# Second feed-forward phase: residual update split between VectorE and GpSimd, with ScalarE normalisation and buffer-release waits rearranged

A Trainium2 kernel in raw Bass, reviewed for correctness before it was run.

## The reference

~~~python
import numpy as np
import jax
import jax.numpy as jnp
def _softmax(x, axis=-1):
    return jax.nn.softmax(x, axis=axis)
def _gelu(x):
    return jax.nn.gelu(x, approximate=True)
def _silu(x):
    return jax.nn.silu(x)
def _sigmoid(x):
    return jax.nn.sigmoid(x)
def _layernorm(x, axis=-1, eps=1e-05):
    m = jnp.mean(x, axis=axis, keepdims=True)
    v = jnp.var(x, axis=axis, keepdims=True)
    return (x - m) / jnp.sqrt(v + eps)
def _scatter_add(tgt, idx, src, axis=0):
    return tgt.at[idx].add(src)
def _segment_sum(src, seg, n):
    return jax.ops.segment_sum(src, seg, n)
kernel_name = 'mk_macaron_d1_jaxref_r8_d34b66'
def setup_inputs(seed: int=0):
    np.random.seed(seed)
    _w = jnp.asarray
    def _L0_attn_setup():
        import jax, jax.numpy as jnp
        import numpy as np
        from jax import lax
        H, KVH, D, CHUNK = (32, 8, 128, 128)
        ROPE_THETA = 10000.0
        RMS_EPS = 1e-05
        def _rope_tables(L):
            inv_freq = 1.0 / ROPE_THETA ** (jnp.arange(0, D, 2, dtype=jnp.float32) / D)
            ang = jnp.arange(L, dtype=jnp.float32)[:, None] * inv_freq
            cos = jnp.concatenate([jnp.cos(ang), jnp.cos(ang)], axis=-1)[:, None, :]
            sin = jnp.concatenate([jnp.sin(ang), jnp.sin(ang)], axis=-1)[:, None, :]
            return (cos, sin)
        def _apply_rope(x, cos, sin):
            half = D // 2
            rot = jnp.concatenate([-x[..., half:], x[..., :half]], axis=-1)
            return x * cos + rot * sin
        key = jax.random.key(seed)
        ks = jax.random.split(key, 10)
        B, L, HID = (1, 512, 512)
        s = lambda fan: 1.0 / np.sqrt(fan)
        return {'hidden_states': jax.random.normal(ks[0], (B, L, HID), jnp.float32), 'Wq': jax.random.normal(ks[1], (H * D, HID), jnp.float32) * s(HID), 'Wk': jax.random.normal(ks[2], (KVH * D, HID), jnp.float32) * s(HID), 'Wv': jax.random.normal(ks[3], (KVH * D, HID), jnp.float32) * s(HID), 'Wo': jax.random.normal(ks[4], (HID, H * D), jnp.float32) * s(H * D), 'Wg': jax.random.normal(ks[5], (H * D, HID), jnp.float32) * (s(HID) * 2 ** (-2.5)), 'Win': jax.random.normal(ks[6], (H, HID), jnp.float32) * s(HID), 'dt_bias': jnp.zeros((H,), jnp.float32), 'A_log_bias': jnp.log(jax.random.uniform(ks[7], (H,), jnp.float32, 1.0, 16.0)), 'gnorm_w': jnp.ones((D,), jnp.float32)}
    _L0_attn_in = _L0_attn_setup()
    def _L0_ffn_setup():
        import jax, jax.numpy as jnp
        import numpy as np
        K_TOP = 8
        key = jax.random.key(seed)
        k1, k2, k3 = jax.random.split(key, 3)
        B, S, H, E = (4, 512, 512, 64)
        hidden_states = jax.random.normal(k1, (B, S, H), dtype=jnp.float32)
        router_weight = jax.random.normal(k2, (E, H), dtype=jnp.float32)
        router_bias = jnp.zeros((E,), dtype=jnp.float32)
        expert_bias = jax.random.normal(k3, (E, H), dtype=jnp.float32) * 0.1
        return {'hidden_states': hidden_states, 'router_weight': router_weight, 'router_bias': router_bias, 'expert_bias': expert_bias}
    _L0_ffn_in = _L0_ffn_setup()
    _d = {'L0_attn_hidden_states': _L0_attn_in['hidden_states'], 'L0_attn_Wq': _L0_attn_in['Wq'], 'L0_attn_Wk': _L0_attn_in['Wk'], 'L0_attn_Wv': _L0_attn_in['Wv'], 'L0_attn_Wo': _L0_attn_in['Wo'], 'L0_attn_Wg': _L0_attn_in['Wg'], 'L0_attn_Win': _L0_attn_in['Win'], 'L0_attn_dt_bias': _L0_attn_in['dt_bias'], 'L0_attn_A_log_bias': _L0_attn_in['A_log_bias'], 'L0_attn_gnorm_w': _L0_attn_in['gnorm_w'], 'L0_ffn_router_weight': _L0_ffn_in['router_weight'], 'L0_ffn_router_bias': _L0_ffn_in['router_bias'], 'L0_ffn_expert_bias': _L0_ffn_in['expert_bias']}
    _x0 = _d['L0_attn_hidden_states']
    _d['L0_attn_hidden_states'] = jax.random.normal(jax.random.fold_in(jax.random.key(seed), 1), (1, 2048, 512), dtype=_x0.dtype)
    del _x0
    return _d
def reference(L0_attn_hidden_states, L0_attn_Wq, L0_attn_Wk, L0_attn_Wv, L0_attn_Wo, L0_attn_Wg, L0_attn_Win, L0_attn_dt_bias, L0_attn_A_log_bias, L0_attn_gnorm_w, L0_ffn_router_weight, L0_ffn_router_bias, L0_ffn_expert_bias):
    def _L0_attn_ref(hidden_states, Wq, Wk, Wv, Wo, Wg, Win, dt_bias, A_log_bias, gnorm_w):
        import jax, jax.numpy as jnp
        import numpy as np
        from jax import lax
        H, KVH, D, CHUNK = (32, 8, 128, 128)
        ROPE_THETA = 10000.0
        RMS_EPS = 1e-05
        def _rope_tables(L):
            inv_freq = 1.0 / ROPE_THETA ** (jnp.arange(0, D, 2, dtype=jnp.float32) / D)
            ang = jnp.arange(L, dtype=jnp.float32)[:, None] * inv_freq
            cos = jnp.concatenate([jnp.cos(ang), jnp.cos(ang)], axis=-1)[:, None, :]
            sin = jnp.concatenate([jnp.sin(ang), jnp.sin(ang)], axis=-1)[:, None, :]
            return (cos, sin)
        def _apply_rope(x, cos, sin):
            half = D // 2
            rot = jnp.concatenate([-x[..., half:], x[..., :half]], axis=-1)
            return x * cos + rot * sin
        B, L, HID = hidden_states.shape
        NC = L // CHUNK
        q = (hidden_states @ Wq.T).reshape(B, L, H, D)
        k = (hidden_states @ Wk.T).reshape(B, L, KVH, D)
        v = (hidden_states @ Wv.T).reshape(B, L, KVH, D)
        cos, sin = _rope_tables(L)
        q = _apply_rope(q, cos, sin)
        k = _apply_rope(k, cos, sin)
        k = jnp.repeat(k, H // KVH, axis=2)
        v = jnp.repeat(v, H // KVH, axis=2)
        dt = jax.nn.softplus(hidden_states @ Win.T + dt_bias)
        A = -jnp.exp(A_log_bias)
        g = dt * A
        def chunked(t):
            return t.transpose(0, 2, 1, 3).reshape(B, H, NC, CHUNK, D)
        qc, kc = (chunked(q), chunked(k))
        xc = chunked(v * dt[..., None])
        gc = g.transpose(0, 2, 1).reshape(B, H, NC, CHUNK)
        G = jnp.cumsum(gc, axis=-1)
        scores = jnp.einsum('bhnid,bhnjd->bhnij', qc, kc)
        idx = jnp.arange(CHUNK)
        causal = idx[:, None] >= idx[None, :]
        decay = jnp.where(causal, jnp.exp(G[..., :, None] - G[..., None, :]), 0.0)
        y_intra = jnp.einsum('bhnij,bhnjd->bhnid', scores * decay, xc)
        Glast = G[..., -1:]
        k_dec = kc * jnp.exp(Glast - G)[..., None]
        cstates = jnp.einsum('bhnjd,bhnje->bhnde', k_dec, xc)
        chunk_decay = jnp.exp(G[..., -1])
        def step(state, inp):
            dec, cs = inp
            return (state * dec + cs, state)
        init = jnp.zeros((B, H, D, D), hidden_states.dtype)
        _, prev = lax.scan(step, init, (chunk_decay.transpose(2, 0, 1)[..., None, None], cstates.transpose(2, 0, 1, 3, 4)))
        prev = prev.transpose(1, 2, 0, 3, 4)
        y_inter = jnp.einsum('bhnid,bhnde->bhnie', qc * jnp.exp(G)[..., None], prev)
        y = (y_intra + y_inter).reshape(B, H, L, D).transpose(0, 2, 1, 3)
        rms = jnp.sqrt(jnp.mean(jnp.square(y), axis=-1, keepdims=True) + RMS_EPS)
        y = y / rms * gnorm_w
        gate = (hidden_states @ Wg.T).reshape(B, L, H, D)
        y = y * (gate * jax.nn.sigmoid(gate))
        return y.reshape(B, L, H * D) @ Wo.T
    def _L0_ffn_ref(hidden_states, router_weight, router_bias, expert_bias):
        import jax, jax.numpy as jnp
        import numpy as np
        K_TOP = 8
        B, S, H = hidden_states.shape
        E = router_weight.shape[0]
        T = B * S
        flat = hidden_states.reshape(T, H)
        logits = jnp.einsum('th,eh->te', flat, router_weight) + router_bias
        scores = jax.nn.softmax(logits, axis=-1)
        topk_w, topk_idx = jax.lax.top_k(scores, K_TOP)
        w_sum = topk_w.sum(axis=-1, keepdims=True)
        w_dense = jnp.zeros((T, E), dtype=scores.dtype).at[jnp.arange(T)[:, None], topk_idx].add(topk_w)
        bias_mix = jnp.einsum('te,eh->th', w_dense, expert_bias)
        out = flat * w_sum + bias_mix
        return out.reshape(B, S, H)
    x = L0_attn_hidden_states
    x = x + 0.5 * _L0_ffn_ref(_layernorm(x, axis=-1), L0_ffn_router_weight, L0_ffn_router_bias, L0_ffn_expert_bias)
    x = x + _L0_attn_ref(_layernorm(x, axis=-1), L0_attn_Wq, L0_attn_Wk, L0_attn_Wv, L0_attn_Wo, L0_attn_Wg, L0_attn_Win, L0_attn_dt_bias, L0_attn_A_log_bias, L0_attn_gnorm_w)
    x = x + 0.5 * _L0_ffn_ref(_layernorm(x, axis=-1), L0_ffn_router_weight, L0_ffn_router_bias, L0_ffn_expert_bias)
    return x
_drawn_inputs = setup_inputs
def setup_inputs(seed=0):
    import zlib
    import numpy as np
    out = dict(_drawn_inputs(seed))
    spreads = {'L0_attn_dt_bias': (0.0, 0.8),
     'L0_attn_gnorm_w': (1.0, 0.6),
     'L0_ffn_router_bias': (0.0, 0.8)}
    factors = {'L0_attn_Win': 2.755, 'L0_attn_A_log_bias': 3.496}
    for name, (base, spread) in spreads.items():
        noise = np.random.default_rng([zlib.crc32(name.encode()), seed]).standard_normal(out[name].shape)
        drawn = base * np.exp(spread * noise) if base else spread * noise
        out[name] = jnp.asarray(drawn.astype(out[name].dtype))
    for name, factor in factors.items():
        out[name] = (out[name] * factor).astype(out[name].dtype)
    return out
~~~

## The kernel before

This version passed the check below.

Parts that the change does not touch are left out, as marked.

~~~python
from contextlib import ExitStack
import numpy as np
import concourse.bass as bass
from concourse import mybir
F32 = mybir.dt.float32
BF16 = mybir.dt.bfloat16
ALU = mybir.AluOpType
ACT = mybir.ActivationFunctionType
AX = mybir.AxisListType
P = 128
HID = 512
KT = HID // P
H, KVH = 32, 8
G = H // KVH
L = 2048
NCH = L // P
BLK = 4
TB = BLK * P
NB = L // TB
NE = 64
TOPK = 8
EPS = 1e-5
GW = G * P
NPIECE = 2 + 3 * G
PK, PQ, PV_, PG, PO = 0, 1, 1 + G, 2 + G, 2 + 2 * G
NFILL = 2 + 2 * G
FILLS = {0: {"A": 0, "B": 1, "C": 2}, 1: {"A": 3, "B": 4, "C": 5}, 2: {"A": 6, "B": 7}, 3: {"A": 8, "C": 9}}
EARLY = {10: (0, 1), 11: (3, 4), 12: (6,), 13: (8,)}
MID = {10: (2,), 11: (5,), 12: (7,), 13: (9,)}
N_EARLY = sum(len(i) for i in EARLY.values())
FIRST = len(FILLS[0])
# ... lines 32 to 58 left out
def build(nc, x, cos, sin, masks, wall, rwt, rb, eb2, wint, dtb, alog, gn, out):
    with ExitStack() as ctx:
        def sb(name, shape, dt=F32):
            return ctx.enter_context(nc.sbuf_tensor(name, shape, dt))
        class Sem:
            def __init__(self, name, per=0, before=0, free=0):
                self.sem = ctx.enter_context(nc.semaphore(name))
# ... lines 66 to 69 left out
        ACC = sb("ACC", [P, NCH, HID])
        XTH = sb("XTH", [P, KT, L], BF16)
        XTL = sb("XTL", [P, KT, L], BF16)
        COS = sb("COS", [P, L])
        SIN = sb("SIN", [P, L])
        WH = sb("WH", [P, NPIECE, HID], BF16)
        WL = sb("WL", [P, NPIECE, HID], BF16)
        STAGE = sb("STAGE", [P, 2, HID])
        EG = sb("EG", [P, NCH * H])
        WJ = sb("WJ", [P, NCH * H])
        DT = sb("DT", [P, NCH * H])
        DCH = sb("DCH", [P, NCH * H])
        GH = sb("GH", [P, NCH * H], BF16)
        GL = sb("GL", [P, NCH * H], BF16)
        IDF = sb("IDF", [P, P])
        MB = sb("MB", [P, 3, P], BF16)
        DM = sb("DM", [P, G, P])
        HALF = sb("HALF", [P, G])
        EPSC = sb("EPSC", [P, G])
        GNH = sb("GNH", [P, 1])
        RWT = sb("RWT", [P, KT, NE])
        RB = sb("RB", [P, NE])
        EBH = sb("EBH", [P, HID], BF16)
        EBL = sb("EBL", [P, HID], BF16)
        BS = sb("BS", [P, 2, BLK, 6])
        MV = sb("MV", [P, 2, BLK, 2])
        VE = sb("VE", [P, 2, BLK])
        RSTD = sb("RSTD", [P, 2, BLK])
        NMR = sb("NMR", [P, 2, BLK])
        BANK = [ctx.enter_context(nc.psum_tensor(f"B{i}", [P, 512], F32)) for i in range(8)]
        RING = BANK[0:2]
        B_S, B_D, B_PV, B_IN, B_CS, B_T = BANK[2:8]
        LOGITS, TURNED, MIX, DOTS = BANK[0], BANK[1], BANK[2:6], BANK[6]
        def memory(stack, tensors):
            return [stack.enter_context(nc.sbuf_tensor(name, shape, dt)) for name, shape, dt in tensors]
        with ExitStack() as over:
            MASKS, ONES, DTB, ALOG, SPD, GF = memory(over, (
                ("MASKS", [P, 3, P], F32), ("ONES", [P, P], F32), ("DTB", [P, H], F32), ("ALOG", [P, H], F32),
                ("SPD", [P, 2, 7, BLK * H], F32), ("GF", [P, NCH * H], F32)))
        MH = sb("MH", [P, G, P], BF16)
        ML = sb("ML", [P, G, P], BF16)
        PF = sb("PF", [P, GW])
        PH = sb("PH", [P, 2, GW], BF16)
        PL = sb("PL", [P, 2, GW], BF16)
        WVF = sb("WVF", [P, G, P])
        WVH = sb("WVH", [P, GW], BF16)
        WVL = sb("WVL", [P, GW], BF16)
        YF = sb("YF", [P, GW])
        SQ = sb("SQ", [P, G, P])
        SS = sb("SS", [P, G])
        RM = sb("RM", [P, G])
        RR = sb("RR", [P, G])
        ZTH = sb("ZTH", [P, GW], BF16)
        ZTL = sb("ZTL", [P, GW], BF16)
        ST = sb("ST", [P, GW])
        STH = sb("STH", [P, GW], BF16)
        STL = sb("STL", [P, GW], BF16)
# ... lines 127 to 136 left out
        QS = sb("QS", [P, 2, TB])
        QF = sb("QF", [P, 2, TB])
        QH = sb("QH", [P, 2, G, TB], BF16)
        QL = sb("QL", [P, 2, G, TB], BF16)
        KH = sb("KH", [P, 2, TB], BF16)
        KL = sb("KL", [P, 2, TB], BF16)
        KDH = sb("KDH", [P, 2, TB], BF16)
        KDL = sb("KDL", [P, 2, TB], BF16)
        VF = sb("VF", [P, 2, TB])
        VH = sb("VH", [P, 2, TB], BF16)
        VL = sb("VL", [P, 2, TB], BF16)
        G2 = sb("G2", [P, BLK + 1, GW])
        KF = sb("KF", [P, TB])
        TH = sb("TH", [P, GW])
        LTF, TRIF = MASKS[:, 0, :], MASKS[:, 1, :]
        LTB, TRIB, IDB = MB[:, 0, :], MB[:, 1, :], MB[:, 2, :]
# ... lines 153 to 196 left out
        f_mv, f_ve, f_rstd, f_nmr = ([Sem(f"{n}{w}", 1) for w in range(2)] for n in ("f_mv", "f_ve", "f_rstd", "f_nmr"))
        f_bs, f_xn = ([Sem(f"{n}{w}", 4) for w in range(2)] for n in ("f_bs", "f_xn"))
        f_tp, f_xnt, f_lg, f_mx, f_mr, f_nm, f_ex = (Sem(n, k) for n, k in (
            ("f_tp", 4), ("f_xnt", 4), ("f_lg", 1), ("f_mx", 1), ("f_mr", 1), ("f_nm", 1), ("f_ex", 1)))
        f_gate, f_l = Sem("f_gate", 9), Sem("f_l", 1)
        f_wt, f_wtc, f_mix, f_ax, f_acc = (Sem(n, k) for n, k in (
            ("f_wt", 1), ("f_wtc", 1), ("f_mix", 4), ("f_ax", 4), ("f_acc", 4)))
        f_tp2, f_xth, f_xtl = (Sem(n, 4) for n in ("f_tp2", "f_xth", "f_xtl"))
        d_dot, d_x, d_abs, d_e, d_e2, d_g, d_gh, d_gl, d_cum, d_exp, d_wj = (Sem(n, 1) for n in (
# ... lines 206 to 225 left out
        def v_use(b):
            return ring_order(False)[("F", b - 1, PV_)] if b else PV_ - NFILL - FIRST
        def gate_use(b):
            return ring_order(False)[("F", b - 1, NFILL - 1)] if b else -1 - FIRST
        def k_use(b):
            return turn_order(False)[("K", b - 1)] if b else -1
        @block.sync
        def _(sp):
# ... lines 234 to 242 left out
            def load_weights(g):
                for i in range(NPIECE):
                    if 2 <= i < PO + 2:
                        signal, k = wl_of(i - 2)
                        sp.wait_ge(signal.sem, signal.at(g, k))
                    else:
                        sp.wait_ge(wol_ready.sem, wol_ready.at(g, (i - 2 - PO) if i > PO else i - 2))
                    sp.dma_start(STAGE[:, i % 2, :], wall[g, i] if isinstance(g, int)
                                 else wall[bass.ds(g, 1), i].rearrange("a p n -> (a p) n")).then_inc(w_landed[i % 2].sem, 16)
            load_weights(0)
            with sp.Fori(1, KVH) as g:
                load_weights(g)
            for k in range(NB):
                sp.wait_ge(f_acc.sem, f_acc.at(NB + k, 3))
                sp.dma_start(out[k], ACC[:, k * BLK:(k + 1) * BLK, :]).then_inc(out_sent.sem, 16)
            sp.wait_ge(out_sent.sem, 16 * NB)
        def chunks_of(f):
            return ACC[:, f % NB * BLK:(f % NB + 1) * BLK, :]
        def dve_stats(dve, w, f, chunks=range(BLK)):
            if w == 0 and f < NB:
                dve.wait_ge(x_landed[f].sem, 16)
            if w == 1:
                dve.wait_ge(f_acc.sem, f_acc.at(f, 3))
            if f:
                dve.wait_ge(f_nmr[w].sem, f_nmr[w].at(f - 1, 0))
            A = chunks_of(f)
# ... lines 269 to 272 left out
            dve.wait_ge(f_bs[w].sem, f_bs[w].at(f, BLK - 1))
            for i in range(BLK):
                ins = nc.vector.bn_aggr(MV[:, w, i, :], BS[:, w, i, :])
            ins.then_inc(f_mv[w].sem, 1)
        def pool_rstd(pool, w, f):
            pool.wait_ge(f_mv[w].sem, f_mv[w].at(f, 0))
            if f:
                pool.wait_ge(f_xn[w].sem, f_xn[w].at(f - 1, 3))
            nc.gpsimd.tensor_tensor(VE[:, w, :], MV[:, w, :, 1], EPSC[:, :], ALU.add)
            nc.gpsimd.tensor_scalar(NMR[:, w, :], MV[:, w, :, 0], -1.0, None, ALU.mult).then_inc(f_ve[w].sem, 1)
            pool.wait_ge(f_ve[w].sem, f_ve[w].at(f, 0))
            nc.gpsimd.tensor_tensor(RSTD[:, w, :], VE[:, w, :], HALF[:, 0:BLK], ALU.pow).then_inc(f_rstd[w].sem, 1)
            pool.wait_ge(f_rstd[w].sem, f_rstd[w].at(f, 0))
            nc.gpsimd.tensor_tensor(NMR[:, w, :], NMR[:, w, :], RSTD[:, w, :], ALU.mult).then_inc(f_nmr[w].sem, 1)
        def act_normalise(act, w, f):
            act.wait_ge(f_nmr[w].sem, f_nmr[w].at(f, 0))
            if w == 1:
                act.wait_ge(f_ax.sem, f_ax.at(f, 3))
            elif 2 <= f < NB + 2:
                act.wait_ge(f_tp2.sem, f_tp2.at(min(f - 2, NB - 1), 3))
            elif f >= NB + 2:
                act.wait_ge(f_ax.sem, f_ax.at(f - 2, 3))
            A = chunks_of(f)
            for i in range(BLK):
                nc.scalar.activation(XN[:, f % 2, i, :], A[:, i, :], ACT.Identity, bias=NMR[:, w, i:i + 1],
                                     scale=RSTD[:, w, i:i + 1]).then_inc(f_xn[w].sem, 1)
        def pe_turn(pe, f):
            for i in range(BLK):
                pe.wait_ge(f_xn[0].sem, f_xn[0].at(f, i))
                if 2 <= f < NB:
                    pe.wait_ge(f_xtl.sem, f_xtl.at(f - 2, i))
                elif f >= NB + 2:
                    pe.wait_ge(f_acc.sem, f_acc.at(f - 2, i))
                elif f % NB:
                    pe.wait_ge(f_xnt.sem, f_xnt.at(f - 1, i))
                for k in range(KT):
                    ins = nc.tensor.transpose(MIX[i][:, k * P:(k + 1) * P], XN[:, f % 2, i, k * P:(k + 1) * P], IDF[:, :])
                ins.then_inc(f_tp.sem, 1)
        def act_turned(act, f):
            for i in range(BLK):
                act.wait_ge(f_tp.sem, f_tp.at(f, i))
                nc.scalar.activation(XNT[:, i, :], MIX[i][:, :], ACT.Copy).then_inc(f_xnt.sem, 1)
        def pe_logits(pe, f):
            if f:
                pe.wait_ge(f_l.sem, f_l.at(f - 1, 0))
            for i in range(BLK):
                pe.wait_ge(f_xnt.sem, f_xnt.at(f, i))
                for k in range(KT):
                    ins = nc.tensor.matmul(LOGITS[:, i * NE:(i + 1) * NE], XNT[:, i, k * P:(k + 1) * P], RWT[:, k, :],
                                           start=(k == 0), stop=(k == KT - 1))
            ins.then_inc(f_lg.sem, 1)
        def dve_gate(dve, f):
            dve.wait_ge(f_lg.sem, f_lg.at(f, 0))
            nc.vector.tensor_tensor(LG[:, :, :], LOGITS[:, 0:BLK * NE].rearrange("p (b e) -> p b e", b=BLK),
                                    RB[:, None, :].broadcast_to([P, BLK, NE]), ALU.add).then_inc(f_l.sem, 1)
            dve.wait_ge(f_l.sem, f_l.at(f, 0))
            for i in range(BLK):
# ... lines 330 to 339 left out
            dve.wait_ge(f_ex.sem, f_ex.at(f, 0))
            nc.vector.tensor_reduce(SUM[:, :], EX[:, :, :], AX.X, ALU.add).then_inc(f_gate.sem, 1)
            nc.vector.tensor_tensor(WU[:, :, :], MK[:, :, :], EX[:, :, :], ALU.mult).then_inc(f_gate.sem, 1)
            dve.wait_ge(f_gate.sem, f_gate.at(f, 1))
            nc.vector.reciprocal(RC[:, :], SUM[:, :]).then_inc(f_gate.sem, 1)
            dve.wait_ge(f_gate.sem, f_gate.at(f, 2))
            nc.vector.tensor_reduce(S8[:, :], WU[:, :, :], AX.X, ALU.add).then_inc(f_gate.sem, 1)
            dve.wait_ge(f_gate.sem, f_gate.at(f, 3))
            nc.vector.tensor_scalar(HRC[:, :], RC[:, :], 0.5, None, ALU.mult).then_inc(f_gate.sem, 1)
            dve.wait_ge(f_gate.sem, f_gate.at(f, 5))
            nc.vector.tensor_tensor(WN[:, :, :], WU[:, :, :], HRC[:, :, None].broadcast_to([P, BLK, NE]), ALU.mult).then_inc(f_gate.sem, 1)
            nc.vector.tensor_tensor(WS[:, :], S8[:, :], HRC[:, :], ALU.mult)
            dve.wait_ge(f_gate.sem, f_gate.at(f, 6))
            nc.vector.tensor_copy(WHL[:, :, 0:NE], WN[:, :, :]).then_inc(f_gate.sem, 1)
# ... lines 354 to 361 left out
        def pe_weights(pe, f):
            pe.wait_ge(f_gate.sem, f_gate.at(f, 8))
            WTP = TURNED[:, 0:256].bitcast(BF16)
# ... lines 365 to 369 left out
            nc.scalar.activation(WT[:, :, :], TURNED[:, 0:256].bitcast(BF16).rearrange("p (b t) -> p b t", b=BLK),
                                 ACT.Copy).then_inc(f_wtc.sem, 1)
        def pe_mix(pe, f):
            pe.wait_ge(f_wtc.sem, f_wtc.at(f, 0))
            for i in range(BLK):
                if (f + 1) % NB:
                    pe.wait_ge(f_xnt.sem, f_xnt.at(f + 1, i))
                nc.tensor.matmul(MIX[i][:, :], WT[:, i, :], EBH[:, :], start=True, stop=False)
                nc.tensor.matmul(MIX[i][:, :], WT[:, i, :], EBL[:, :], start=False, stop=True).then_inc(f_mix.sem, 1)
        def dve_scaled(dve, f):
            A = chunks_of(f)
            dve.wait_ge(f_xn[0].sem, f_xn[0].at(f, 3))
            for i in range(BLK):
                nc.vector.scalar_tensor_tensor(A[:, i, :], XN[:, f % 2, i, :], WS[:, i:i + 1], A[:, i, :],
                                               ALU.mult, ALU.add).then_inc(f_ax.sem, 1)
        def dve_add(dve, f):
            A = chunks_of(f)
            for i in range(BLK):
                dve.wait_ge(f_ax.sem, f_ax.at(f, i))
                dve.wait_ge(f_mix.sem, f_mix.at(f, i))
                nc.vector.tensor_tensor(A[:, i, :], A[:, i, :], MIX[i][:, :], ALU.add).then_inc(f_acc.sem, 1)
        def pe_turn2(pe, f):
            for i in range(BLK):
                pe.wait_ge(f_xn[1].sem, f_xn[1].at(f, i))
                pe.wait_ge(f_acc.sem, f_acc.at(f, i))
                for k in range(KT):
                    ins = nc.tensor.transpose(MIX[i][:, k * P:(k + 1) * P], XN[:, f % 2, i, k * P:(k + 1) * P], IDF[:, :])
                ins.then_inc(f_tp2.sem, 1)
        def pe_dt(pe, f):
            for i in range(BLK):
                pe.wait_ge(f_xtl.sem, f_xtl.at(f, i))
                tok = f * TB + i * P
                for k in range(KT):
                    ins = mm3(DOTS[:, (f * BLK + i) * H:(f * BLK + i + 1) * H],
                              XTH[:, k, tok:tok + P], XTL[:, k, tok:tok + P], WINH[:, k, :], WINL[:, k, :],
                              k == 0, k == KT - 1)
            ins.then_inc(d_dot.sem, 1)
        def act_turned2(act, f):
            for i in range(BLK):
                act.wait_ge(f_tp2.sem, f_tp2.at(f, i))
                nc.scalar.activation(XTH[:, :, f * TB + i * P:f * TB + (i + 1) * P],
                                     MIX[i][:, :].rearrange("p (k t) -> p k t", k=KT), ACT.Copy).then_inc(f_xth.sem, 1)
        def dve_turned2(dve, f):
            for i in range(BLK):
                dve.wait_ge(f_xth.sem, f_xth.at(f, i))
                tok = f * TB + i * P
                nc.vector.tensor_tensor(XTL[:, :, tok:tok + P], MIX[i][:, :].rearrange("p (k t) -> p k t", k=KT),
                                        XTH[:, :, tok:tok + P], ALU.subtract).then_inc(f_xtl.sem, 1)
        BH = BLK * H
# ... lines 419 to 423 left out
        def dve_dt_in(dve, f):
            dve.wait_ge(d_dot.sem, d_dot.at(f, 0))
            nc.vector.tensor_tensor(rows(SPX[:, f % 2]), rows(DOTS[:, f * BH:(f + 1) * BH]), by_head(DTB), ALU.add).then_inc(d_x.sem, 1)
            dve.wait_ge(d_x.sem, d_x.at(f, 0))
            nc.vector.scalar_tensor_tensor(SPA[:, f % 2], SPX[:, f % 2], -1.0, SPX[:, f % 2], ALU.mult, ALU.max).then_inc(d_abs.sem, 1)
# ... lines 429 to 431 left out
        def dve_dt(dve, f):
            dve.wait_ge(d_e.sem, d_e.at(f, 0))
            nc.vector.tensor_scalar(SP2[:, f % 2], SPE[:, f % 2], 2.0, None, ALU.add).then_inc(d_e2.sem, 1)
            dve.wait_ge(d_e2.sem, d_e2.at(f, 0))
            nc.vector.reciprocal(SPR[:, f % 2], SP2[:, f % 2]).then_inc(d_series.sem, 1)
# ... lines 437 to 445 left out
            for i, d in enumerate((15, 13, 11, 9, 7, 5, 3)):
                dve.wait_ge(d_series.sem, d_series.at(f, 3 + i))
                nc.vector.scalar_tensor_tensor(p, p, 1.0 / d, y, ALU.add, ALU.mult).then_inc(d_series.sem, 1)
            dve.wait_ge(d_series.sem, d_series.at(f, 10))
            nc.vector.scalar_tensor_tensor(p, p, 1.0, s, ALU.add, ALU.mult).then_inc(d_series.sem, 1)
            dve.wait_ge(d_series.sem, d_series.at(f, 11))
            nc.vector.scalar_tensor_tensor(DT[:, cols], p, 2.0, x_, ALU.mult, ALU.add).then_inc(d_series.sem, 1)
            dve.wait_ge(d_series.sem, d_series.at(f, 12))
            dve.wait_ge(a_ready.sem, 1)
            nc.vector.scalar_tensor_tensor(rows(GF[:, cols]), rows(DT[:, cols]), -1.0, by_head(ALOG), ALU.mult, ALU.mult).then_inc(d_g.sem, 1)
        def pool_dt(pool, f):
            cols = slice(f * BH, (f + 1) * BH)
            pool.wait_ge(d_g.sem, d_g.at(f, 0))
            nc.gpsimd.tensor_copy(GH[:, cols], GF[:, cols]).then_inc(d_gh.sem, 1)
            pool.wait_ge(d_gh.sem, d_gh.at(f, 0))
            nc.gpsimd.tensor_tensor(GL[:, cols], GF[:, cols], GH[:, cols], ALU.subtract).then_inc(d_gl.sem, 1)
        def pe_sums(pe, f):
            pe.wait_ge(d_g.sem, d_g.at(f, 0))
# ... lines 464 to 473 left out
        def pool_wj(pool, f):
            cols = slice(f * BH, (f + 1) * BH)
            pool.wait_ge(d_exp.sem, d_exp.at(f, 0))
            nc.gpsimd.tensor_tensor(WJ[:, cols], WJ[:, cols], DT[:, cols], ALU.mult).then_inc(d_wj.sem, 1)
        @block.tensor
        def _(pe):
# ... lines 480 to 642 left out
        def _(act):
# ... lines 644 to 656 left out
            def last_use(g, i):
                order = ring_order(False)
                act.wait_ge(ring_full.sem, ring_full.at(g, order[("F", NB - 2, i if i <= PV_ else NFILL - 1)]))
            def swap(g, b, j, use):
                sl = (j + 1) % 2
                act.wait_ge(ring_full.sem, ring_full.at(g, use))
                act.wait_ge(qf_ready.sem, qf_ready.at(g, 5 * b + j - (2 if j else 1)))
                nc.scalar.activation(QS[0:64, sl, :], bank(use)[64:128, :], ACT.Copy)
                nc.scalar.activation(QS[64:128, sl, :], bank(use)[0:64, :], ACT.Copy).then_inc(swap_ready.sem, 1)
# ... lines 666 to 720 left out
            for k in range(NB):
# ... lines 722 to 732 left out
                split_hi(0, 3 * k)
                act_normalise(act, 1, k)
                act_turned2(act, k)
                if k + 2 < NB:
                    act_normalise(act, 0, k + 2)
            act_dt_exp(act, NB - 1)
            for item in range(NFILL):
# ... lines 740 to 754 left out
            def step(g, n, last, first=False):
                b, s = divmod(n, BLK)
                ring = ring_order(last)
                def slot(x, part):
                    if x not in filled(n, last):
                        return
                    item = filled(n, last)[x]
                    use = item - FIRST if first else ring[("F", b, item)]
                    if item < PV_:
                        (swap(g, b + 1, item, use) if part == 0 else hi(g, b + 1, item))
                    elif part == 0 and item == PV_:
                        values(g, b + 1, use)
                    elif part == 0:
                        gate(g, b + 1, item - PG, use, use - 1)
                def next_weights(when):
                    for i in () if last else when.get(n, ()):
                        last_use(g, i)
                        split_hi(g + 1, i)
# ... lines 773 to 800 left out
                    for i in range(PO + 2, NPIECE):
                        split_hi(g, i)
                if filled(n, last).get("B", 0) >= PG:
                    slot("B", 0)
                slot("A", 1)
                slot("C", 0)
                slot("B", 1)
                if s == 1 and filled(n, last):
                    keys_hi(g, b + 1)
            step(0, 0, False, True)
            with act.Fori(0, KVH - 1) as g:
                for n in steps(False):
                    step(g, n, False)
            for n in steps(True):
                step(KVH - 1, n, True)
            act_normalise(act, 0, NB)
            zt_hi(KVH - 1, NCH - 1, ring_order(True)[("W", NCH - 2)])
            act_turned(act, NB)
            act_normalise(act, 0, NB + 1)
            for f in range(NB, 2 * NB):
                act_exp(act, f)
                if f + 1 < 2 * NB:
                    act_turned(act, f + 1)
                act_weights(act, f)
                if f + 2 < 2 * NB:
                    act_normalise(act, 0, f + 2)
        @block.gpsimd
        def _(pool):
            for signal in (pl_ready, ql_ready, wvf_ready, wvl_ready, rm_ready):
                pool.sem_inc(signal.sem, signal.free)
            nc.gpsimd.memset(HALF[:, :], -0.5).then_inc(const_pool.sem, 1)
            nc.gpsimd.memset(EPSC[:, :], EPS).then_inc(const_pool.sem, 1)
            pool.wait_ge(const_pool.sem, 2)
            def split_lo(g, i):
                pool.wait_ge(wh_ready.sem, wh_ready.at(g, i))
                nc.gpsimd.tensor_tensor(WL[:, i, :], STAGE[:, i % 2, :], WH[:, i, :], ALU.subtract).then_inc(wl_of(i)[0].sem, 1)
            def times_sin(g, b, j):
                sl = (j + 1) % 2
                pool.wait_ge(swap_ready.sem, swap_ready.at(g, 5 * b + j))
                t0 = b % NB * TB
                nc.gpsimd.tensor_tensor(QS[:, sl, :], QS[:, sl, :], SIN[:, t0:t0 + TB], ALU.mult).then_inc(sin_ready.sem, 1)
            def lo(g, b, j):
                pool.wait_ge(qh_ready.sem, qh_ready.at(g, 5 * b + j))
                if j:
                    ins = nc.gpsimd.tensor_tensor(QL[:, b % 2, j - 1, :], QF[:, (j - 1) % 2, :], QH[:, b % 2, j - 1, :], ALU.subtract)
                else:
                    ins = nc.gpsimd.tensor_tensor(KL[:, b % 2, :], KF[:, :], KH[:, b % 2, :], ALU.subtract)
                ins.then_inc(ql_ready.sem, 1)
            def tab(T, g, n):
                at = n % NCH * H + n // NCH * G
                return T[:, at + g * G:at + (g + 1) * G] if isinstance(g, int) else T[:, bass.ds(g * G + at, G)]
            def masked_g(g, n):
                pool.wait_ge(logdecay_full.sem, logdecay_full.at(g, n - 1))
                tri = TRIB[:, None, :].broadcast_to([P, G, P])
                nc.gpsimd.tensor_tensor(MH[:, :, :], tri, tab(GH, g, n)[:, :, None].broadcast_to([P, G, P]), ALU.mult)
                nc.gpsimd.tensor_tensor(ML[:, :, :], tri, tab(GL, g, n)[:, :, None].broadcast_to([P, G, P]), ALU.mult).then_inc(m_ready.sem, 1)
            def masked_dt(g, n):
                pool.wait_ge(p_ready.sem, p_ready.at(g, n - 1))
                nc.gpsimd.tensor_tensor(DM[:, :, :], TRIB[:, None, :].broadcast_to([P, G, P]),
                                        tab(DT, g, n)[:, :, None].broadcast_to([P, G, P]), ALU.mult).then_inc(dm_ready.sem, 1)
            def weighted_v(g, n):
# ... lines 862 to 866 left out
                if s == 0:
                    pool.wait_ge(v_ready.sem, v_ready.at(g, b))
                nc.gpsimd.tensor_tensor(WVF[:, :, :], VF[:, b % 2, None, s * P:(s + 1) * P].broadcast_to([P, G, P]),
                                            tab(WJ, g, n)[:, :, None].broadcast_to([P, G, P]), ALU.mult).then_inc(wvf_ready.sem, 1)
            def wv_lo(g, n):
# ... lines 872 to 874 left out
                pool.wait_ge(cs_full.sem, cs_full.at(g, cs_event(n - 1)))
                nc.gpsimd.tensor_tensor(WVL[:, :], WVF[:, :, :].rearrange("p h e -> p (h e)"), WVH[:, :], ALU.subtract).then_inc(wvl_ready.sem, 1)
            def p_lo(g, n):
                pool.wait_ge(ph_ready.sem, ph_ready.at(g, n))
                nc.gpsimd.tensor_tensor(PL[:, n % 2, :], PF[:, :], PH[:, n % 2, :], ALU.subtract).then_inc(pl_ready.sem, 1)
            def inv_rms(g, n):
                pool.wait_ge(ss_ready.sem, ss_ready.at(g, n))
                nc.gpsimd.tensor_tensor(RM[:, :], SS[:, :], EPSC[:, :], ALU.add).then_inc(rm_ready.sem, 1)
                pool.wait_ge(rm_ready.sem, rm_ready.at(g, n))
                pool.wait_ge(z_ready.sem, z_ready.at(g, n - 1))
                nc.gpsimd.tensor_tensor(RR[:, :], RM[:, :], HALF[:, :], ALU.pow).then_inc(rr_ready.sem, 1)
            pool_rstd(pool, 0, 0)
            pool_rstd(pool, 0, 1)
            for k in range(NB):
                if k >= 2:
                    pool_wj(pool, k - 2)
                for i in range(max(3 * k - 2, 0), 3 * k + 1):
                    split_lo(0, i)
                pool_rstd(pool, 1, k)
                if k + 2 < NB:
                    pool_rstd(pool, 0, k + 2)
                if k:
                    pool_dt(pool, k - 1)
# ... lines 898 to 914 left out
            def step(g, n, last):
# ... lines 916 to 928 left out
                sine("A")
                if not filled(n, last):
                    inv_rms(g, n)
                if nxt and filled(n, last):
                    wv_lo(g, n + 1)
                if not (last and n >= NCH - 2):
                    masked_dt(g, n + 2)
                if nxt and not filled(n, last):
                    wv_lo(g, n + 1)
                sine("B")
                if filled(n, last):
                    inv_rms(g, n)
                for i in () if last else MID.get(n, ()):
                    split_lo(g + 1, i)
                sine("C")
            step(0, 0, False)
            with pool.Fori(0, KVH - 1) as g:
                for n in steps(False):
                    step(g, n, False)
            for n in steps(True):
                step(KVH - 1, n, True)
            for f in range(NB, 2 * NB):
                pool_rstd(pool, 0, f)
        @block.vector
        def _(dve):
            for signal in (ql2_ready, s_ready, p_ready, qf_ready, ring_free, turn_free, z_ready, wol_ready, inter_read, y_ready, ss_ready,
                           st_ready, stl_ready):
                dve.sem_inc(signal.sem, signal.free)
            dve_stats(dve, 0, 0)
            dve.wait_ge(c_landed.sem, 16 * 9)
            nc.vector.tensor_copy(MB[:, :, :], MASKS[:, :, :]).then_inc(const_dve.sem, 1)
            nc.vector.memset(ONES[:, :], 1.0).then_inc(const_dve.sem, 1)
            nc.vector.tensor_scalar(GNH[:, :], GN[:, :], 0.5, None, ALU.mult).then_inc(const_dve.sem, 1)
            dve.wait_ge(const_act.sem, 2)
            nc.vector.tensor_tensor(EBL[:, :], EBF[:, :], EBH[:, :], ALU.subtract).then_inc(const_dve.sem, 1)
            nc.vector.tensor_tensor(WINL[:, :, :], WINF[:, :, :], WINH[:, :, :], ALU.subtract).then_inc(const_dve.sem, 2)
            dve_stats(dve, 0, 1)
            for k in range(NB):
                dve_gate(dve, k)
                if k:
                    dve_dt_in(dve, k - 1)
                dve_scaled(dve, k)
                dve_add(dve, k)
                dve_stats(dve, 1, k)
                if k:
# ... lines 974 to 980 left out
            def tab(T, g, n):
                at = n % NCH * H + n // NCH * G
                return T[:, at + g * G:at + (g + 1) * G] if isinstance(g, int) else T[:, bass.ds(g * G + at, G)]
            def rotate(g, b, j, use, part):
                dst = QF[:, (j - 1) % 2, :] if j else KF[:, :]
                t0 = b % NB * TB
                if part == 0:
                    dve.wait_ge(swap_ready.sem, swap_ready.at(g, 5 * b + j))
                    dve.wait_ge(qh_ready.sem, qh_ready.at(g, 5 * b + j - 2))
                    if j <= 1:
                        dve.wait_ge(ql_ready.sem, ql_ready.at(g, 2 * b - 2 + j))
                    else:
                        dve.wait_ge(ql2_ready.sem, ql2_ready.at(g, 3 * b + j - 3))
                    if j == 0:
                        dve.wait_ge(kt_full.sem, kt_full.at(g, b - 1))
                    nc.vector.tensor_tensor(dst, bank(use)[:, :], COS[:, t0:t0 + TB], ALU.mult).then_inc(ring_free.sem, 1)
                else:
                    dve.wait_ge(ring_free.sem, ring_free.at(g, use))
                    dve.wait_ge(sin_ready.sem, sin_ready.at(g, 5 * b + j))
                    nc.vector.tensor_tensor(dst, dst, QS[:, (j + 1) % 2, :], ALU.add).then_inc(qf_ready.sem, 1)
            def q_lo(g, b, j):
                dve.wait_ge(qh_ready.sem, qh_ready.at(g, 5 * b + j))
# ... lines 1003 to 1008 left out
            def silu2(g, b, s, use):
                dve.wait_ge(tanh_ready.sem, tanh_ready.at(g, 4 * b + s))
                slot_of = s + b % 2 * (s == BLK - 1)
                dve.wait_ge(z_ready.sem, z_ready.at(g, 4 * (b - (2 if s == BLK - 1 else 1)) + s))
                nc.vector.scalar_tensor_tensor(G2[:, slot_of, :], TH[:, :], 1.0, bank(use)[:, :], ALU.add, ALU.mult).then_inc(ring_free.sem, 1)
            def keys_lo(g, b):
                dve.wait_ge(kdh_ready.sem, kdh_ready.at(g, b))
# ... lines 1016 to 1025 left out
            def combine(g, n):
# ... lines 1027 to 1036 left out
                dve.wait_ge(intra_full.sem, intra_full.at(g, n))
                nc.vector.tensor_tensor(YF[:, :], B_PV[:, :], YF[:, :], ALU.add).then_inc(y_ready.sem, 1)
            def update_state(g, n):
                if n % NCH == NCH - 1:
# ... lines 1041 to 1058 left out
            def sum_squares(g, n):
                dve.wait_ge(sq_ready.sem, sq_ready.at(g, n))
                dve.wait_ge(rm_ready.sem, rm_ready.at(g, n - 1))
                nc.vector.tensor_reduce(SS[:, :], SQ[:, :, :], AX.X, ALU.add).then_inc(ss_ready.sem, 1)
            def gated(g, n):
                b, s = divmod(n, BLK)
# ... lines 1065 to 1083 left out
            def add_out(g, n, use):
                dve.wait_ge(ring_full.sem, ring_full.at(g, use))
                nc.vector.tensor_tensor(ACC[:, n % NCH, :], ACC[:, n % NCH, :], bank(use)[:, :], ALU.add).then_inc(ring_free.sem, 1)
            for item in range(NFILL):
                use = item - NFILL - FIRST
# ... lines 1089 to 1101 left out
            def step(g, n, last, first=False):
                b, s = divmod(n, BLK)
                ring = ring_order(last)
                def slot(x, part):
                    if x not in filled(n, last):
                        return
                    item = filled(n, last)[x]
                    use = item - FIRST if first else ring[("F", b, item)]
                    if item < PV_:
                        rotate(g, b + 1, item, use, part)
# ... lines 1112 to 1117 left out
                if not first and filled(n - 1, last):
                    before = filled(n - 1, last)
                    if (n - 1) % BLK == 0:
                        rotate(g, (n - 1) // BLK + 1, before["C"], -1 if n == 1 else ring[("F", (n - 1) // BLK, before["C"])], 1)
                        q_lo(g, (n - 1) // BLK + 1, before["B"])
                        q_lo(g, (n - 1) // BLK + 1, before["C"])
                    elif (n - 1) % BLK == 1:
                        q_lo(g, (n - 1) // BLK + 1, before["B"])
                for i in () if last else EARLY.get(n, ()):
                    w_lo(g + 1, i)
                if n == 1:
# ... lines 1129 to 1150 left out
                if n == 1:
                    for k in range(2, G):
                        wo_lo(g, k)
                slot("C", 0)
                slot("B", 1)
                gated(g, n)
                if s == 1 and filled(n, last):
                    keys_lo(g, b + 1)
                if not first:
                    add_out(g, n - 1, ring[("W", n - 1)])
            step(0, 0, False, True)
            with dve.Fori(0, KVH - 1) as g:
                for n in steps(False):
                    step(g, n, False)
            for n in steps(True):
                step(KVH - 1, n, True)
            zt_lo(KVH - 1, NCH - 1, ring_order(True)[("W", NCH - 2)])
            dve_stats(dve, 0, NB + 1)
            add_out(KVH - 1, NCH - 1, ring_order(True)[("W", NCH - 1)])
            for f in range(NB, 2 * NB):
                dve_gate(dve, f)
                dve_scaled(dve, f)
                if f + 2 < 2 * NB:
                    dve_stats(dve, 0, f + 2)
                dve_add(dve, f)
def constants():
    f = np.float32
    inv = f(1.0) / np.power(f(10000.0), np.arange(0, P, 2, dtype=f) / f(P), dtype=f)
    ang = np.arange(L, dtype=f)[None, :] * np.concatenate([inv, inv])[:, None]
    cos, sin = np.cos(ang, dtype=f), np.sin(ang, dtype=f)
    sin[:P // 2] *= f(-1.0)
    t = np.arange(P)
    masks = np.concatenate([(t[:, None] > t[None, :]), (t[:, None] <= t[None, :]), (t[:, None] == t[None, :])], 1).astype(f)
    return cos, sin, masks
def kernel(**inputs):
    import concourse.bacc as bacc
    from concourse.bass_utils import run_bass_kernel_spmd
    a = {k.replace("L0_attn_", "").replace("L0_ffn_", ""): np.asarray(v) for k, v in inputs.items()}
    def by_tile(w):
        return w.reshape(w.shape[0], KT, P).transpose(2, 1, 0)
    cos, sin, masks = constants()
    wall = np.empty((KVH, NPIECE, P, HID), a["Wq"].dtype)
    for g in range(KVH):
        wall[g, PK] = by_tile(a["Wk"][g * P:(g + 1) * P]).reshape(P, HID)
        wall[g, PV_] = by_tile(a["Wv"][g * P:(g + 1) * P]).reshape(P, HID)
        for h in range(G):
# ... lines 1197 to 1209 left out
    aps = [nc.dram_tensor(k, v.shape, mybir.dt.from_np(v.dtype), kind="ExternalInput").ap() for k, v in arrays.items()]
    o = nc.dram_tensor("out", (NB, P, BLK, HID), F32, kind="ExternalOutput").ap()
# ... lines 1212 to 1215 left out
~~~

## The change

In the last phase, the first three token blocks should no longer take two VectorE passes over the residual. VectorE forms `XN*WS + MIX` in place in `XN`, and the otherwise idle GpSimd adds that to `ACC`. MIX banks are released to TensorE by `f_ax`, and `XN` slots are released to ScalarE by `f_acc`. Normalisation moves behind the next block's exponential so that ScalarE does not stall early, and the final block keeps the old VectorE path.

~~~diff
--- before.py
+++ after.py
@@ -290,9 +290,9 @@
                 act.wait_ge(f_ax.sem, f_ax.at(f, 3))
             elif 2 <= f < NB + 2:
                 act.wait_ge(f_tp2.sem, f_tp2.at(min(f - 2, NB - 1), 3))
             elif f >= NB + 2:
-                act.wait_ge(f_ax.sem, f_ax.at(f - 2, 3))
+                act.wait_ge(f_acc.sem, f_acc.at(f - 2, 3))
             A = chunks_of(f)
             for i in range(BLK):
                 nc.scalar.activation(XN[:, f % 2, i, :], A[:, i, :], ACT.Identity, bias=NMR[:, w, i:i + 1],
                                      scale=RSTD[:, w, i:i + 1]).then_inc(f_xn[w].sem, 1)
@@ -301,9 +301,9 @@
                 pe.wait_ge(f_xn[0].sem, f_xn[0].at(f, i))
                 if 2 <= f < NB:
                     pe.wait_ge(f_xtl.sem, f_xtl.at(f - 2, i))
                 elif f >= NB + 2:
-                    pe.wait_ge(f_acc.sem, f_acc.at(f - 2, i))
+                    pe.wait_ge(f_ax.sem, f_ax.at(f - 2, i))
                 elif f % NB:
                     pe.wait_ge(f_xnt.sem, f_xnt.at(f - 1, i))
                 for k in range(KT):
                     ins = nc.tensor.transpose(MIX[i][:, k * P:(k + 1) * P], XN[:, f % 2, i, k * P:(k + 1) * P], IDF[:, :])
@@ -387,8 +387,18 @@
             for i in range(BLK):
                 dve.wait_ge(f_ax.sem, f_ax.at(f, i))
                 dve.wait_ge(f_mix.sem, f_mix.at(f, i))
                 nc.vector.tensor_tensor(A[:, i, :], A[:, i, :], MIX[i][:, :], ALU.add).then_inc(f_acc.sem, 1)
+        def dve_mixed(dve, f):
+            dve.wait_ge(f_xn[0].sem, f_xn[0].at(f, 3))
+            for i in range(BLK):
+                dve.wait_ge(f_mix.sem, f_mix.at(f, i))
+                nc.vector.scalar_tensor_tensor(XN[:, f % 2, i, :], XN[:, f % 2, i, :], WS[:, i:i + 1], MIX[i][:, :],
+                                               ALU.mult, ALU.add).then_inc(f_ax.sem, 1)
+        def pool_sum(pool, f, i):
+            pool.wait_ge(f_ax.sem, f_ax.at(f, i))
+            A = chunks_of(f)
+            nc.gpsimd.tensor_tensor(A[:, i, :], A[:, i, :], XN[:, f % 2, i, :], ALU.add).then_inc(f_acc.sem, 1)
         def pe_turn2(pe, f):
             for i in range(BLK):
                 pe.wait_ge(f_xn[1].sem, f_xn[1].at(f, i))
                 pe.wait_ge(f_acc.sem, f_acc.at(f, i))
@@ -818,13 +828,13 @@
             act_turned(act, NB)
             act_normalise(act, 0, NB + 1)
             for f in range(NB, 2 * NB):
                 act_exp(act, f)
+                if NB + 1 < f + 1 < 2 * NB:
+                    act_normalise(act, 0, f + 1)
                 if f + 1 < 2 * NB:
                     act_turned(act, f + 1)
                 act_weights(act, f)
-                if f + 2 < 2 * NB:
-                    act_normalise(act, 0, f + 2)
         @block.gpsimd
         def _(pool):
             for signal in (pl_ready, ql_ready, wvf_ready, wvl_ready, rm_ready):
                 pool.sem_inc(signal.sem, signal.free)
@@ -946,10 +956,15 @@
                 for n in steps(False):
                     step(g, n, False)
             for n in steps(True):
                 step(KVH - 1, n, True)
+            pool_rstd(pool, 0, NB)
+            pool_rstd(pool, 0, NB + 1)
             for f in range(NB, 2 * NB):
-                pool_rstd(pool, 0, f)
+                if f + 2 < 2 * NB:
+                    pool_rstd(pool, 0, f + 2)
+                for i in range(BLK if f + 1 < 2 * NB else 0):
+                    pool_sum(pool, f, i)
         @block.vector
         def _(dve):
             for signal in (ql2_ready, s_ready, p_ready, qf_ready, ring_free, turn_free, z_ready, wol_ready, inter_read, y_ready, ss_ready,
                            st_ready, stl_ready):
@@ -1168,12 +1183,15 @@
             dve_stats(dve, 0, NB + 1)
             add_out(KVH - 1, NCH - 1, ring_order(True)[("W", NCH - 1)])
             for f in range(NB, 2 * NB):
                 dve_gate(dve, f)
-                dve_scaled(dve, f)
                 if f + 2 < 2 * NB:
                     dve_stats(dve, 0, f + 2)
-                dve_add(dve, f)
+                if f + 1 < 2 * NB:
+                    dve_mixed(dve, f)
+            dve_scaled(dve, 2 * NB - 1)
+            dve.wait_ge(f_acc.sem, f_acc.at(2 * NB - 2, 3))
+            dve_add(dve, 2 * NB - 1)
 def constants():
     f = np.float32
     inv = f(1.0) / np.power(f(10000.0), np.arange(0, P, 2, dtype=f) / f(P), dtype=f)
     ang = np.arange(L, dtype=f)[None, :] * np.concatenate([inv, inv])[:, None]
~~~

## The check

The check is the build for the chip, then a run in the instruction-level simulator with its race detector on. The run must end, and the outputs must be finite and agree with the reference within bounds. The ways it can end:

A. it passes
B. a data race: two accesses to the same memory (SBUF, PSUM or DRAM) that nothing orders, a PSUM bank conflict among them
C. a semaphore race: a wait that different increments can meet, or an increment or clear that is not ordered with a wait and can change what the wait sees
D. deadlock or hang: instructions wait on each other for ever, whether the build finds the cycle, the simulator stops, or the run times out
E. NaN or inf turns up in an output or on the way
F. wrong values: finite, but they differ from the reference by more than the check allows
G. a read of memory that was never written or still holds another tile's data, or an access out of bounds
H. the build refuses the kernel: no space, an operand or instruction that the hardware rules do not allow, or a check of the builder such as low-precision accumulation
I. the chip stops the program with an error

## The review, before the run

NB = 4, so the affected blocks are f = 4..7. Blocks 4, 5 and 6 take `dve_mixed` and `pool_sum`; block 7 takes `dve_scaled` and `dve_add`.

**XN written in place.** `dve_mixed(f)` overwrites `XN[:, f % 2]`, which ScalarE wrote and TensorE transposes read.
- The ScalarE write is covered by `dve.wait_ge(f_xn[0].sem, f_xn[0].at(f, 3))`.
- The transposes are covered by the `f_mix` wait. `pe_mix(f)` needs weights from the gate, which needs logits, which wait on `f_xnt(f)`, which waits on `f_tp(f)`.
- GpSimd reads `XN` after `f_ax.at(f, i)`.
- The next writer, `act_normalise(0, f + 2)`, now waits on `f_acc.at(f - 2, 3)`, which GpSimd raises after reading. The old `f_ax` wait would have been a race here, and it was changed.

**MIX banks.** The only VectorE reader for f = 4..6 is `dve_mixed`, which raises `f_ax(f, i)`.
- `pe_turn(6)` and `pe_turn(7)` wait on `f_ax(4, i)` and `f_ax(5, i)`, so the banks are free.
- `pe_mix(5)` and `pe_mix(6)` also wait on `f_xnt(f + 1, i)`.
- `pe_mix(7)` has no such wait. It follows `f_gate(7, 8)`, which VectorE raises after `dve_mixed(6)`. Before the change it relied the same way on `dve_add(6)`.

**ACC.** `pool_sum(f, i)` follows `f_ax(f, i)`, which follows `f_xn(f, 3)`. ScalarE has therefore read the block, and the statistics behind `f_nmr(f)` are done. The output DMA waits on `f_acc.at(NB + k, 3)`, now raised by GpSimd for k = 0..2.

**Counts.** `f_ax` gets four increments per block, always from VectorE. `f_acc` also gets four per block: VectorE through f = 3, GpSimd for 4..6, VectorE for 7.
- The first handover is ordered by GpSimd's wait on `f_ax(4, 0)`.
- The second is ordered by `dve.wait_ge(f_acc.sem, f_acc.at(2 * NB - 2, 3))`.
- With plain numbering, GpSimd takes the count from 16 to 28 and VectorE from 28 to 32. Increments from the two engines never mix.

**Deadlock trace.**
- GpSimd runs rstd 4, 5, 6, sum 4, rstd 7, sum 5, sum 6.
- VectorE runs gate 4, stats 6, mixed 4, gate 5, stats 7, mixed 5, gate 6, mixed 6, gate 7, scaled 7, add 7.
- ScalarE runs exp 4, turned 5, weights 4, exp 5, normalise 6, turned 6, weights 5, exp 6, normalise 7, turned 7, weights 6, and then block 7.
- Stats 6 needs rstd 5, which needs normalise 4, issued before the loop.
- Normalise 6 needs rstd 6 and sum 4. Sum 4 needs mix 4, whose inputs turned 5 and weights 4 come earlier.
- Rstd 7 needs stats 7 and normalise 6, and neither needs sum 5.
- Normalise 7 needs sum 5, hence mix 5, which needs turned 6 and weights 5, both already issued.

**Least trusted place.** The TensorE body is not shown. ScalarE now normalises f + 1 after `act_exp(f)`, so `pe_logits(f)` must come before `pe_turn(f + 1)` on TensorE. The reverse order would have been legal before the change and would hang now. It would have made logits wait for the previous block's accumulation for nothing, and the surrounding handshakes suggest turn, logits and mix in the natural order.

**Other reuse.**
- `WHL` is rewritten by gate f + 1 only after `dve_mixed(f)` has waited on all four `f_mix` values.
- `WS` is complete before the mix, because the gate waits on later VectorE increments.
- `RSTD` and `NMR` are protected by the unchanged `f_xn` wait in `pool_rstd`. `MV` and `BS` are protected by the `f_nmr` wait in `dve_stats`.

**Operands.** `scalar_tensor_tensor` has one PSUM tensor input, which the Trainium skill's PSUM page permits; `silu2` already uses that form. GpSimd touches only SBUF, as that page requires. `XN` is used as fp32 throughout.

**Numerics.** Only the association of three fp32 terms changes.

Chances: A 90%, B 3%, C 2%, D 3%, E 0.3%, F 1%, G 0.3%, H 0.3%, I 0.1%.

Forecast: A

## The result

The version passed the check.

## An earlier try

An earlier version of this change failed with a semaphore race:

~~~text
SemaphoreRace: DVE (I-10721) increments semaphore 172:f_acc from 30 to 31 and is not ordered after SP (I-215)'s wait for it >= 28, which can be met by Pool (I-7767) (incremented it to 25), Pool (I-7769) (incremented it to 26), Pool (I-7771) (incremented it to 27), Pool (I-7773) (incremented it to 28) and also by Pool (I-7767) (incremented it to 25), Pool (I-7769) (incremented it to 26), Pool (I-7771) (incremented it to 27) and this update: on hardware the wait may pass after either.
~~~

From that version to this one:

~~~diff
--- before.py
+++ after.py
@@ -392,22 +392,18 @@
             dve.wait_ge(f_xn[0].sem, f_xn[0].at(f, 3))
             for i in range(BLK):
                 dve.wait_ge(f_mix.sem, f_mix.at(f, i))
                 nc.vector.scalar_tensor_tensor(XN[:, f % 2, i, :], XN[:, f % 2, i, :], WS[:, i:i + 1], MIX[i][:, :],
                                                ALU.mult, ALU.add).then_inc(f_ax.sem, 1)
         def pool_sum(pool, f, i):
             pool.wait_ge(f_ax.sem, f_ax.at(f, i))
             A = chunks_of(f)
             nc.gpsimd.tensor_tensor(A[:, i, :], A[:, i, :], XN[:, f % 2, i, :], ALU.add).then_inc(f_acc.sem, 1)
-        def dve_sum(dve, f, i):
-            dve.wait_ge(f_ax.sem, f_ax.at(f, i))
-            A = chunks_of(f)
-            nc.vector.tensor_tensor(A[:, i, :], A[:, i, :], XN[:, f % 2, i, :], ALU.add).then_inc(f_acc.sem, 1)
         def pe_turn2(pe, f):
             for i in range(BLK):
                 pe.wait_ge(f_xn[1].sem, f_xn[1].at(f, i))
                 pe.wait_ge(f_acc.sem, f_acc.at(f, i))
                 for k in range(KT):
                     ins = nc.tensor.transpose(MIX[i][:, k * P:(k + 1) * P], XN[:, f % 2, i, k * P:(k + 1) * P], IDF[:, :])
                 ins.then_inc(f_tp2.sem, 1)
         def pe_dt(pe, f):
             for i in range(BLK):
@@ -960,19 +956,19 @@
                 for n in steps(False):
                     step(g, n, False)
             for n in steps(True):
                 step(KVH - 1, n, True)
             pool_rstd(pool, 0, NB)
             pool_rstd(pool, 0, NB + 1)
             for f in range(NB, 2 * NB):
                 if f + 2 < 2 * NB:
                     pool_rstd(pool, 0, f + 2)
-                for i in range(0, BLK, 2 if f == 2 * NB - 1 else 1):
+                for i in range(BLK if f + 1 < 2 * NB else 0):
                     pool_sum(pool, f, i)
         @block.vector
         def _(dve):
             for signal in (ql2_ready, s_ready, p_ready, qf_ready, ring_free, turn_free, z_ready, wol_ready, inter_read, y_ready, ss_ready,
                            st_ready, stl_ready):
                 dve.sem_inc(signal.sem, signal.free)
             dve_stats(dve, 0, 0)
             dve.wait_ge(c_landed.sem, 16 * 9)
             nc.vector.tensor_copy(MB[:, :, :], MASKS[:, :, :]).then_inc(const_dve.sem, 1)
@@ -1184,21 +1180,23 @@
             for n in steps(True):
                 step(KVH - 1, n, True)
             zt_lo(KVH - 1, NCH - 1, ring_order(True)[("W", NCH - 2)])
             dve_stats(dve, 0, NB + 1)
             add_out(KVH - 1, NCH - 1, ring_order(True)[("W", NCH - 1)])
             for f in range(NB, 2 * NB):
                 dve_gate(dve, f)
                 if f + 2 < 2 * NB:
                     dve_stats(dve, 0, f + 2)
-                dve_mixed(dve, f)
-            for i in range(1, BLK, 2):
-                dve_sum(dve, 2 * NB - 1, i)
+                if f + 1 < 2 * NB:
+                    dve_mixed(dve, f)
+            dve_scaled(dve, 2 * NB - 1)
+            dve.wait_ge(f_acc.sem, f_acc.at(2 * NB - 2, 3))
+            dve_add(dve, 2 * NB - 1)
 def constants():
     f = np.float32
     inv = f(1.0) / np.power(f(10000.0), np.arange(0, P, 2, dtype=f) / f(P), dtype=f)
     ang = np.arange(L, dtype=f)[None, :] * np.concatenate([inv, inv])[:, None]
     cos, sin = np.cos(ang, dtype=f), np.sin(ang, dtype=f)
     sin[:P // 2] *= f(-1.0)
     t = np.arange(P)
     masks = np.concatenate([(t[:, None] > t[None, :]), (t[:, None] <= t[None, :]), (t[:, None] == t[None, :])], 1).astype(f)
     return cos, sin, masks
~~~

## Which parts matter

Each of these was run through the same check:

- the change without its part at lines 294 to 294 (from `act.wait_ge(f_ax.sem, f_ax.at(f - 2, 3))`) of the kernel before: failed with a data race ("RaceCondition: Single-core race (core 0) / WRITE(XN) without proper synchronization with prior op READ(XN) which is Pool instruction #1334, but this WRITE is only synchronized with Pool instructions through #1333. / Prior Instruction I-7743 :  PL TensorTensor wait:S[f_ax]>=17 out=[dt.float32@ACC_set:[[8192, 128], [1, 512]]] in=[dt.float32@ACC_set:[[8192, 128], [1, 512]], dt.float32@XN_set:[[4096, 128], [1, 512]]] op=AluOpType.add  update:S[f_acc]++1")
- the change without its part at lines 305 to 305 (from `pe.wait_ge(f_acc.sem, f_acc.at(f - 2, i))`) of the kernel before: passed the check

## Why

The change rests on two resources that now pass between engines, `XN` slots and the count in `f_acc`. Both are ordered by explicit waits, and the runs cover both.

**XN slots.** For f = 4, 5 and 6, VectorE rewrites `XN[:, f % 2]` in place and GpSimd reads it in `pool_sum`. The next writer is ScalarE in `act_normalise(act, 0, f + 2)`, for f + 2 = 6 and 7. Its wait `act.wait_ge(f_acc.sem, f_acc.at(f - 2, 3))` holds it until the last GpSimd read of that block.

With the old `f_ax` wait put back, the check failed: "WRITE(XN) without proper synchronization with prior op READ(XN) which is Pool instruction #1334". The instruction named there waits for `S[f_ax]>=17`. With four increments per block and no offset, 17 is 4·4 + 0 + 1, so it is `pool_sum` for block 4, chunk 0. The write was ordered only "through #1333". That fits the Pool order, in which `pool_rstd(pool, 0, 6)` comes just before that sum and raises the `f_nmr` that ScalarE does wait for.

**MIX banks.** `dve_mixed` is the only reader of the mix results in `MIX` for blocks 4 to 6 (ScalarE reads the turned blocks there earlier, under `f_xnt`), and it raises `f_ax`, so `pe.wait_ge(f_ax.sem, f_ax.at(f - 2, i))` is enough for TensorE. The old `f_acc` wait also passed, because `f_acc` follows `f_ax` through `pool_sum`. This part of the change only loosens a wait and is not needed for correctness.

**The count in f_acc.** VectorE takes it to 16, GpSimd from 16 to 28, and VectorE from 28 to 32. SP sends the blocks at 20, 24, 28 and 32.

The earlier try split block 7 between GpSimd and VectorE, and its VectorE part waited only on `f_ax` of block 7. That leads back through `f_xn` of block 7 to `f_acc` at 24, the end of block 5, and says nothing of `pool_sum` for block 6. A VectorE increment could therefore stand in for GpSimd's 28th, and the wait "for it >= 28" could release block 6 before its last chunk was summed.

Now block 7 is all VectorE, and `dve.wait_ge(f_acc.sem, f_acc.at(2 * NB - 2, 3))` waits for 28 before `dve_add` raises 29 to 32. Removing that wait alone was not run. Block 7's `f_ax` and `f_mix` do not pass through block 6's sums, so the same race would be expected.

**Order within each queue.** Two nearby orders would close a cycle; neither was run.
- On Pool, `pool_rstd` for block 7 comes after `pool_sum` for block 4. If it came first, Pool would wait there for `f_xn` of block 6. ScalarE's normalisation of block 6 would wait for `f_acc` at 20, and those increments would stand later in Pool's queue.
- On ScalarE, `act_weights` for block 4 comes before the normalisation of block 6. If the normalisation came first, ScalarE would wait there for `f_acc` at 20. GpSimd's sums would wait for VectorE's mix step, VectorE for `f_mix`, and TensorE for the weights copy that stands later in ScalarE's queue.

**What the evidence does not settle.** The TensorE body and the `Sem` class are left out. That TensorE does not turn block f + 1 before block f's logits, for f = 5 and 6, is known only because the run ended. The numbering is inferred from the printed 17 and 28, which agree with it. No run removes the new VectorE wait or the ScalarE reordering by itself.

## On a chip

The pass does not show whether the new split is faster. `pool_sum` reads two SBUF operands, and the Trainium skill's SBUF page says a GpSimd instruction that reads SBUF and a VectorE instruction with two SBUF inputs block each other on the shared port, so the overlap with the gate arithmetic may be smaller than planned. No chip run is shown.

## The review in hindsight

The forecast was right. Two steps decided it. The first was the `XN` release: "The old `f_ax` wait would have been a race here, and it was changed." The run with the old wait put back failed in exactly that way.

The second was the count of `f_acc`, with the engines taking it from 16 to 28 and from 28 to 32 and each handover tied to a wait. The earlier try failed at the second handover.

The review did not say what that second wait prevents. Following block 7's `f_ax` and `f_mix` back would have shown that they reach only `f_acc` at 24, so the added wait is the sole order before 28. It also put its least trust in the TensorE order, while the fault of the earlier try lay in the shared counter. With the TensorE body left out, that caution was fair, and its conclusion on the order held.

## What to carry to other kernels

When work moves to another engine, check that each buffer's release is ordered after every reader, the new one included; a wait on an earlier stage can leave the new reader unordered, as the restored `f_ax` wait showed. When two engines raise one counting semaphore, list every wait value and check that the second engine's first increment is ordered after the first engine's last one. If it is not, a wait can be met by the wrong increment, even though the total comes out right. A wait on a later stage than needed can still be correct, as the run that kept `f_acc` in `pe_turn` showed.
